# A change to a kernel

A Trainium2 kernel in Tile for eight cores. Each change is traced through the code before it is run; then its result is given, and at the end why.

## The inputs

From the reference program:

~~~python
kernel_name = 'mk_seq_preln_d1_jaxref_r8_0cb931'
~~~

The reference program's inputs, by name, type and shape, before any split over the cores:

~~~text
L0_attn_x: bfloat16 [4, 512, 128]
L0_attn_W_B: bfloat16 [128, 128]
L0_attn_b_B: bfloat16 [128]
L0_attn_W_C: bfloat16 [128, 128]
L0_attn_b_C: bfloat16 [128]
L0_attn_W_dt1: bfloat16 [128, 32]
L0_attn_b_dt1: bfloat16 [32]
L0_attn_W_dt2: bfloat16 [32, 128]
L0_attn_b_dt2: bfloat16 [128]
L0_attn_omega_base: bfloat16 [128]
L0_attn_D: bfloat16 [128]
L0_attn_W_out: bfloat16 [128, 128]
L0_attn_b_out: bfloat16 [128]
L0_ffn_Wr: bfloat16 [8, 128]
L0_ffn_W1: bfloat16 [8, 512, 128]
L0_ffn_W2: bfloat16 [8, 128, 512]
L0_ffn_W3: bfloat16 [8, 512, 128]
~~~

## The kernel

This version passes the check below.

~~~python
import math
import concourse.bass as bass
from concourse import mybir
ACT = mybir.ActivationFunctionType
ALU = mybir.AluOpType
AX = mybir.AxisListType
ET = mybir.EngineType
F32 = mybir.dt.float32
BF = mybir.dt.bfloat16
FH = mybir.dt.float16
I32 = mybir.dt.int32
GROUPS = [list(range(8))]
RANKS = ("core_a", "core_b", "hbm")
MAGIC = 12582912.0
NE = 8
CAP = 72
NS = 7 * CAP
def input_shard_spec():
    return {
        "L0_attn_x": (("core_a", "core_b"), None, None),
        "L0_ffn_W1": (RANKS, None, None),
        "L0_ffn_W2": (RANKS, None, None),
        "L0_ffn_W3": (RANKS, None, None),
    }
def kernel(tc, ins, outs):
    nc = tc.nc
    out = outs[0]
    P = 128
    def row(name):
        return ins[name][:].rearrange("(o n) -> o n", o=1)
    with tc.tile_pool(name="c", bufs=1) as cp, tc.tile_pool(name="w", bufs=4) as wp, \
            tc.tile_pool(name="ps", bufs=2, space=bass.MemoryType.PSUM) as pp, \
            tc.manual_schedule(engines={ET.PE, ET.DVE, ET.Activation, ET.Pool, ET.SP}):
        pid = nc.partition_id(engines=[ET.DVE, ET.PE])
        half = pid % 2
        def ps(tag, dt=F32):
            t = pp.tile([P, 512], F32, name="ps_" + tag, tag=tag)
            return t if dt == F32 else t[:].bitcast(dt)
        mm = nc.tensor.matmul
        def add(o, l, r):
            mm(o, l, r, start=False, stop=True, skip_group_check=True)
        def load(t, src):
            nc.sync.dma_start(out=t, in_=src)
        def col(name):
            return ins[name][:].rearrange("(n o) -> n o", o=1)
        xt = cp.tile([P, 2, 2, P], BF, name="xt")
        load(xt[:], ins["L0_attn_x"][0].rearrange("(c p t) d -> p c t d", c=2, p=P))
        wd1 = cp.tile([P, 32], BF, name="wd1")
        load(wd1[:], ins["L0_attn_W_dt1"][:, :])
        wd2 = cp.tile([32, P], BF, name="wd2")
        load(wd2[:], ins["L0_attn_W_dt2"][:, :])
        rows = cp.tile([1, 5, P], BF, name="rows")
        load(rows[:, 0], row("L0_attn_b_dt2"))
        load(rows[:, 1], row("L0_attn_b_B"))
        bd1 = cp.tile([32, 1], BF, name="bd1")
        load(bd1[:], col("L0_attn_b_dt1"))
        load(rows[:, 4], row("L0_attn_omega_base"))
        w13 = cp.tile([P, 2, 4, P], BF, name="w13")
        load(w13[:, 0], ins["L0_ffn_W1"][0].rearrange("(p b) d -> p b d", p=P))
        wb = cp.tile([P, P], BF, name="wb")
        load(wb[:], ins["L0_attn_W_B"][:, :])
        load(w13[:, 1], ins["L0_ffn_W3"][0].rearrange("(p b) d -> p b d", p=P))
        wr = cp.tile([NE, P], BF, name="wr")
        load(wr[:], ins["L0_ffn_Wr"][:, :])
        dcol = cp.tile([P, 2], BF, name="dcol")
        load(dcol[:, 0:1], col("L0_attn_D"))
        wo = cp.tile([P, P], BF, name="wo")
        load(wo[:], ins["L0_attn_W_out"][:, :])
        w2n = cp.tile([P, 512], BF, name="w2n")
        load(w2n[:], ins["L0_ffn_W2"][0])
        wc = cp.tile([P, P], BF, name="wc")
        load(wc[:], ins["L0_attn_W_C"][:, :])
        load(rows[:, 2], row("L0_attn_b_C"))
        load(rows[:, 3], row("L0_attn_b_out"))
        load(dcol[:, 1:2], col("L0_attn_b_out"))
        scr = cp.tile([P, 2], F32, name="scr")
        hpi = cp.tile([P, 1], F32, name="hpi")
        nc.vector.memset(hpi[:], math.pi / 2)
        nc.scalar.activation(out=scr[:, 0:1], in_=hpi[:], func=ACT.Softplus)
        nhalf = cp.tile([P, 2], F32, name="nhalf")
        nc.vector.memset(nhalf[:], -0.5)
        zer = cp.tile([1, 256], BF, name="zer")
        nc.vector.memset(zer[:], 0.0)
        onb = cp.tile([P, 512], BF, name="onb")
        nc.gpsimd.memset(onb[:], 1.0)
        onh = cp.tile([P, P], FH, name="onh")
        def diag(name, dt, one, n=P):
            t = cp.tile([P, P], dt, name=name)
            nc.gpsimd.affine_select(out=t[0:n, 0:n], in_=one[0:n, 0:n], pattern=[[-1, n]], base=0, channel_multiplier=1,
                                    compare_op=ALU.is_equal, fill=0.0)
            return t
        idb = diag("idb", BF, onb)
        nc.gpsimd.memset(onh[:], 1.0)
        idh = diag("idh", FH, onh)
        win = cp.tile([P, 2, 6, P], FH, name="win")
        nc.gpsimd.memset(win[:, :, 0:2], 1.0)
        nc.gpsimd.memset(win[:, :, 4:6], 0.0)
        for (j, b, base) in ((0, 2, 0), (0, 3, -1), (1, 2, 0), (1, 3, 0)):
            nc.gpsimd.affine_select(out=win[:, j, b], in_=onh[:], pattern=[[1, P]], base=base, channel_multiplier=-1,
                                    compare_op=ALU.is_ge, fill=0.0)
        tri, strict = win[:, 0, 2], win[:, 0, 3]
        iot = cp.tile([P, NS], FH, name="iot")
        nc.gpsimd.iota(iot[:], pattern=[[1, NS]], base=1, channel_multiplier=0, allow_small_or_imprecise_dtypes=True)
        sid = cp.tile([P, 7], F32, name="sid")
        nc.gpsimd.iota(sid[:], pattern=[[-CAP, 7]], base=6 * CAP + 1, channel_multiplier=1, allow_small_or_imprecise_dtypes=True)
        brow = cp.tile([1, 7], FH, name="brow")
        nc.gpsimd.iota(brow[:], pattern=[[-CAP, 7]], base=6 * CAP + 1, channel_multiplier=0, allow_small_or_imprecise_dtypes=True)
        def rsqrt(v, name):
            ve = cp.tile([P, 2], F32, name=name + "e")
            nc.vector.tensor_scalar(out=ve[:], in0=v, scalar1=1e-5, scalar2=None, op0=ALU.add)
            y = cp.tile([P, 2], F32, name=name)
            nc.gpsimd.tensor_tensor(out=y[:], in0=ve[:], in1=nhalf[:], op=ALU.pow)
            return y
        def busy(n, w=256):
            t = ps("t")
            for _ in range(n):
                mm(t[:, 0:w], onb[:, 0:P], onb[:, 0:w], start=True, stop=True)
        pv = ps("h", BF)
        nc.tensor.transpose(pv[0:32, 0:P], wd1[:], idb[:])
        wd1T = cp.tile([32, P], BF, name="wd1T")
        nc.scalar.copy(out=wd1T[:], in_=pv[0:32, 0:P])
        busy(2)
        pw = ps("h")
        mm(pw[:, 0:P], wd1T[:], wd2[:], start=True, stop=True)
        w12 = cp.tile([P, P], FH, name="w12")
        nc.scalar.copy(out=w12[:], in_=pw[:, 0:P])
        pom = ps("h")
        mm(pom[:, 0:P], onb[0:1, 0:P], rows[:, 4], start=True, stop=True)
        omc = cp.tile([P, P], FH, name="omc")
        nc.scalar.mul(omc[:], pom[:, 0:P], 1.0 / (2 * math.pi))
        w13T = cp.tile([P, 2, 512], BF, name="w13T")
        w2T = cp.tile([P, 512], BF, name="w2T")
        wall13 = cp.tile([P, NE, 2, 512], BF, name="wall13")
        wall2 = cp.tile([P, NE, 512], BF, name="wall2")
        def wtrans(j, tag):
            pt = ps(tag, BF)
            for b in range(4):
                src = w13[:, j, b] if j < 2 else w2n[:].rearrange("d (f b) -> d b f", b=4)[:, b]
                nc.tensor.transpose(pt[:, b * P:(b + 1) * P], src, idb[:])
            return pt[:, 0:512]
        woff = 2 - half * 2
        zbs = []
        for c in range(2):
            zb = ps("z")
            zbs.append(zb)
            mm(zb[:].rearrange("p (k t s) -> p k t s", k=2, t=2), onb[0:1, 0:P],
               rows[:, 0:2].unsqueeze(2).to_broadcast([1, 2, 2, P]), start=True, stop=True)
            add(zb[:, 0:256].rearrange("p (t s) -> p t s", t=2), bd1[:].to_broadcast([32, P]), wd2[:].unsqueeze(1).to_broadcast([32, 2, P]))
        pt1 = wtrans(0, "t")
        nc.scalar.copy(out=w13T[:, 0], in_=pt1)
        mv = cp.tile([P, 4, 2], F32, name="mv")
        xn = cp.tile([P, 2, 2, P], FH, name="xn")
        xnT = cp.tile([P, 2, 2, P], FH, name="xnT")
        st = cp.tile([P, 4, 6], F32, name="st")
        rstd = []
        for c in range(2):
            for k in (2 * c, 2 * c + 1):
                nc.vector.bn_stats(out=st[:, k], in_=xt[:, c, k % 2])
            for k in (2 * c, 2 * c + 1):
                nc.vector.bn_aggr(out=mv[:, k], in_=st[:, k])
            rstd.append(rsqrt(mv[:, 2 * c:2 * c + 2, 1], f"r{c}"))
        for c in range(2):
            pt = ps("t", FH)
            for t in range(2):
                k = 2 * c + t
                nc.vector.tensor_scalar(out=xn[:, c, t], in0=xt[:, c, t], scalar1=mv[:, k, 0:1], scalar2=rstd[c][:, t:t + 1],
                                        op0=ALU.subtract, op1=ALU.mult)
                nc.tensor.transpose(pt[:, t * P:(t + 1) * P], xn[:, c, t], idh[:])
            nc.scalar.copy(out=xnT[:, c].rearrange("p t f -> p (t f)"), in_=pt[:, 0:256])
            if c == 0:
                pt3 = wtrans(1, "m")
        nc.vector.tensor_copy(out=w13T[:, 1], in_=pt3)
        wst = cp.tile([NE, 6], F32, name="wst")
        nc.vector.bn_stats(out=wst[:], in_=wr[:])
        diagD = cp.tile([P, P], BF, name="diagD")
        nc.vector.tensor_tensor(out=diagD[:], in0=idb[:], in1=dcol[:, 0:1].to_broadcast([P, P]), op=ALU.mult)
        wmv = cp.tile([NE, 2], F32, name="wmv")
        nc.vector.bn_aggr(out=wmv[:], in_=wst[:])
        wrc = cp.tile([NE, P], FH, name="wrc")
        nc.vector.tensor_scalar(out=wrc[:], in0=wr[:], scalar1=wmv[:, 0:1], scalar2=None, op0=ALU.subtract)
        cs = cp.tile([P, 2, 2, 2, P], FH, name="cs")
        prd = cp.tile([P, 2, 2, 2, P], FH, name="prd")
        dw = cp.tile([P, 2, 2, P], FH, name="dw")
        con = cp.tile([P, 2, 2, P], FH, name="con")
        dt = cp.tile([P, 2, 2, P], FH, name="dt")
        kk = cp.tile([P, 2, 256], F32, name="kk")
        rr = cp.tile([P, 2, 2, P], F32, name="rr")
        ra = cp.tile([P, 2, 2, P], F32, name="ra")
        for c in range(2):
            zb = zbs[c]
            for t in range(2):
                add(zb[:, t * P:(t + 1) * P], xnT[:, c, t], w12[:])
            for t in range(2):
                add(zb[:, (2 + t) * P:(3 + t) * P], xnT[:, c, t], wb[:])
            nc.scalar.activation(out=dt[:, c].rearrange("p t s -> p (t s)"), in_=zb[:, 0:256], func=ACT.Softplus)
        xnTf = xnT[:].rearrange("p c t f -> p (c t f)")
        xtf = xt[:].rearrange("p c t f -> p (c t f)")
        own = xnTf[:, bass.ds(half * 256, 256)]
        pp1 = ps("t", BF)
        nc.tensor.transpose(pp1[:, 0:P], wo[:], idb[:])
        for j in range(2):
            nc.tensor.transpose(pp1[:, (j + 1) * P:(j + 2) * P], xtf[:, bass.ds(half * 256 + j * P, P)], idb[:])
        phs = []
        def phase(c):
            ph = ps("h")
            phs.append(ph)
            phv = ph[:, 0:256].rearrange("p (t s) -> p t s", t=2)
            if c:
                for t in range(2):
                    mm(phv, onh[:], dw[:, 0, t].unsqueeze(1).to_broadcast([P, 2, P]), start=t == 0, stop=True, skip_group_check=True)
            mm(phv, tri, dw[:, c, 0].unsqueeze(1).to_broadcast([P, 2, P]), start=c == 0, stop=True, skip_group_check=True)
            add(ph[:, 0:P], strict, dw[:, c, 1])
            add(ph[:, P:256], tri, dw[:, c, 1])
        def content(c):
            nc.vector.tensor_tensor(out=con[:, c].rearrange("p t s -> p (t s)"), in0=zbs[c][:, 256:512], in1=xn[:, c].rearrange("p t s -> p (t s)"), op=ALU.mult)
        def rnd(c):
            nc.vector.tensor_scalar(out=kk[:, c], in0=phs[c][:, 0:256], scalar1=MAGIC, scalar2=MAGIC, op0=ALU.add, op1=ALU.subtract)
        def rem(c):
            nc.vector.tensor_tensor(out=rr[:, c].rearrange("p t s -> p (t s)"), in0=phs[c][:, 0:256], in1=kk[:, c], op=ALU.subtract)
        def mag(c):
            nc.vector.tensor_scalar(out=ra[:, c].bitcast(I32), in0=rr[:, c].bitcast(I32), scalar1=0x7FFFFFFF, scalar2=None, op0=ALU.bitwise_and)
        for c in range(2):
            nc.vector.tensor_tensor(out=dw[:, c], in0=dt[:, c], in1=omc[:].unsqueeze(1).to_broadcast([P, 2, P]), op=ALU.mult)
            phase(c)
            if c == 0:
                wxT = cp.tile([P, 3, P], BF, name="wxT")
                nc.scalar.copy(out=wxT[:].rearrange("p k f -> p (k f)"), in_=pp1[:, 0:384])
                nc.scalar.activation(out=scr[:, 1:2], in_=dt[:, 1, 0, 0:1], func=ACT.Silu)
        pp2 = ps("m", FH)
        nc.tensor.transpose(pp2[:, 0:NE], wrc[:], idh[0:NE, 0:NE])
        wrT = cp.tile([P, 3, NE], FH, name="wrT")
        nc.scalar.copy(out=wrT[:, 0], in_=pp2[:, 0:NE])
        pcT = ps("t")
        mm(pcT[:, 0:256], rows[:, 2], onb[0:1, 0:256], start=True, stop=True)
        add(pcT[:, 0:256], wc[:], own)
        CT = cp.tile([P, 256], F32, name="CT")
        nc.scalar.copy(out=CT[:], in_=pcT[:, 0:256])
        pl = ps("z")
        py = ps("z")
        content(0)
        rnd(0)
        nc.vector.tensor_tensor(out=wrT[:, 1], in0=wrT[:, 0], in1=dcol[:, 0:1].to_broadcast([P, NE]), op=ALU.mult)
        rem(0)
        rnd(1)
        mag(0)
        rem(1)
        mag(1)
        content(1)
        for c in range(2):
            nc.scalar.activation(out=cs[:, c, :, 1], in_=rr[:, c], func=ACT.Sin, scale=6.283185)
            nc.scalar.activation(out=cs[:, c, :, 0], in_=ra[:, c], func=ACT.Sin, scale=-6.283185, bias=hpi[:])
        mm(py[:, 0:256].rearrange("p (j s) -> p j s", j=2), onb[0:1, 0:P], rows[:, 3].unsqueeze(1).to_broadcast([1, 2, P]), start=True, stop=True)
        add(py[:, 0:256], idb[:], xtf[:, bass.ds(half * 256, 256)])
        for j in range(2):
            add(py[:, j * P:(j + 1) * P], xnTf[:, bass.ds(half * 256 + j * P, P)], diagD[:])
        pp3 = ps("m")
        mm(pp3[:, 0:NE], wxT[:, 0], wrT[:, 0], start=True, stop=True)
        nc.scalar.copy(out=wrT[:, 2], in_=pp3[:, 0:NE])
        pt2 = wtrans(2, "t")
        nc.scalar.copy(out=w2T[:], in_=pt2)
        with tc.collective(replica_groups=GROUPS, shared_outs=[wall13[:], wall2[:]], sems=2) as cc:
            s0, s1 = cc.sems
            i0 = cc.remote_dma_broadcast_einops(wall13[:].rearrange("p r j f -> p r (j f)"), w13T[:].rearrange("p j f -> p (j f)"), remote_sem=s0, repeat="R p f -> S p R f")
            i1 = cc.remote_dma_broadcast_einops(wall2[:], w2T[:], remote_sem=s1, repeat="R p f -> S p R f")
            cc.wait_inc(s0, i0, acquire=[wall13[:]])
            cc.wait_inc(s1, i1, acquire=[wall2[:]])
        pmem = [ps("m") for _ in range(2)]
        for c in range(2):
            for t in range(2):
                nc.vector.tensor_tensor(out=prd[:, c, t], in0=cs[:, c, t], in1=con[:, c, t].unsqueeze(1).to_broadcast([P, 2, P]), op=ALU.mult)
                for j in range(2):
                    mm(pmem[j][:, 0:256], win[:, j].rearrange("p b m -> p (b m)")[:, bass.ds(woff * P + (2 * c + t) * P, P)],
                       prd[:, c, t].rearrange("p k s -> p (k s)"), start=(c + t == 0), stop=(c + t == 2))
            if c == 0:
                mm(pl[:, 0:16].rearrange("p (t e) -> p t e", t=2), dcol[:, 1:2].to_broadcast([P, P]), wrT[:, 0].unsqueeze(1).to_broadcast([P, 2, NE]), start=True, stop=True)
                for j in range(2):
                    add(pl[:, j * NE:(j + 1) * NE], wxT[:, 1 + j], wrT[:, 0])
                    add(pl[:, j * NE:(j + 1) * NE], xnTf[:, bass.ds(half * 256 + j * P, P)], wrT[:, 1])
        u = cp.tile([P, 2, 2, P], BF, name="u")
        csf = cs[:].rearrange("p c t k s -> p (c t k s)")
        for j in range(2):
            nc.vector.tensor_tensor(out=u[:, j].rearrange("p k s -> p (k s)"), in0=pmem[j][:, 0:256],
                                    in1=csf[:, bass.ds(half * 512 + j * 256, 256)], op=ALU.mult)
        prT = ps("t")
        retT = cp.tile([P, 2, P], BF, name="retT")
        for j in range(2):
            js = slice(j * P, (j + 1) * P)
            mm(prT[:, js], u[:, j, 0], idb[:], start=True, stop=False)
            mm(prT[:, js], u[:, j, 1], idb[:], start=False, stop=True)
        st2 = cp.tile([P, 2, 6], F32, name="st2")
        mv2 = cp.tile([P, 2, 2], F32, name="mv2")
        for j in range(2):
            js = slice(j * P, (j + 1) * P)
            nc.vector.tensor_tensor(out=retT[:, j], in0=prT[:, js], in1=CT[:, js], op=ALU.mult)
            add(pl[:, j * NE:(j + 1) * NE], retT[:, j], wrT[:, 2])
            add(py[:, js], retT[:, j], wo[:])
        plv = pl[:, 0:16].rearrange("p (t e) -> p t e", t=2)
        nc.vector.bn_stats(out=st2[:, 0], in_=py[:, 0:P])
        mo = cp.tile([P, 2], F32, name="mo")
        nc.vector.tensor_reduce(out=mo[:], in_=plv[:, :, 1:NE], op=ALU.max, axis=AX.X)
        nc.vector.bn_stats(out=st2[:, 1], in_=py[:, P:256])
        msk = cp.tile([P, 2, 7], FH, name="msk")
        nc.vector.tensor_tensor(out=msk[:], in0=plv[:, :, 1:NE], in1=mo[:].unsqueeze(2).to_broadcast([P, 2, 7]), op=ALU.is_equal)
        pk = ps("h")
        pkv = pk[:, 0:14].rearrange("p (t e) -> p t e", t=2)
        mm(pkv, onh[0:1, :], brow[:].unsqueeze(1).to_broadcast([1, 2, 7]), start=True, stop=True)
        for (a, t, s) in ((strict, 0, 0), (onh[:], 1, 0), (strict, 1, 1)):
            add(pkv[:, t], a, msk[:, s])
        for j in range(2):
            nc.vector.bn_aggr(out=mv2[:, j], in_=st2[:, j])
        yr = rsqrt(mv2[:, :, 1], "r2")
        sp = cp.tile([P, 2, 7], F32, name="sp")
        nc.vector.tensor_tensor(out=sp[:], in0=pkv, in1=msk[:], op=ALU.mult)
        ma = cp.tile([P, 2], F32, name="ma")
        nc.vector.tensor_tensor(out=ma[:], in0=plv[:, :, 0], in1=mo[:], op=ALU.max)
        pos = cp.tile([P, 2], F32, name="pos")
        nc.vector.tensor_reduce(out=pos[:], in_=sp[:], op=ALU.max, axis=AX.X)
        xn2 = cp.tile([P, 2, P], FH, name="xn2")
        xn2T = cp.tile([P, 256], FH, name="xn2T")
        pm = cp.tile([P, 2, NS], FH, name="pm")
        for t in range(2):
            nc.vector.tensor_scalar(out=pm[:, t], in0=iot[:], scalar1=pos[:, t:t + 1], scalar2=None, op0=ALU.is_equal)
        pt = ps("t", FH)
        nb = cp.tile([P, 1], F32, name="nb")
        nc.vector.scalar_tensor_tensor(out=nb[:], in0=mv2[:, 1, 0:1], scalar=-1.0, in1=yr[:, 1:2], op0=ALU.mult, op1=ALU.mult)
        nc.vector.tensor_scalar(out=xn2[:, 0], in0=py[:, 0:P], scalar1=mv2[:, 0, 0:1], scalar2=yr[:, 0:1], op0=ALU.subtract, op1=ALU.mult)
        nc.scalar.activation(out=xn2[:, 1], in_=py[:, P:256], func=ACT.Identity, scale=yr[:, 1:2], bias=nb[:])
        for t in range(2):
            nc.tensor.transpose(pt[:, t * P:(t + 1) * P], xn2[:, t], idh[:])
        nc.scalar.copy(out=xn2T[:], in_=pt[:, 0:256])
        lsh = cp.tile([P, 2, NE], F32, name="lsh")
        nc.vector.tensor_tensor(out=lsh[:], in0=plv, in1=ma[:].unsqueeze(2).to_broadcast([P, 2, NE]), op=ALU.subtract)
        lsc = cp.tile([P, 2, NE], F32, name="lsc")
        nc.vector.tensor_tensor(out=lsc[:], in0=lsh[:], in1=yr[:].unsqueeze(2).to_broadcast([P, 2, NE]), op=ALU.mult)
        th = cp.tile([P, 2, NE], F32, name="th")
        acc0 = ps("m")
        accr = ps("m")
        xs = cp.tile([P, 7, CAP], FH, name="xs")
        xsf = xs[:].rearrange("p e c -> p (e c)")
        pmT = cp.tile([P, 7, 256], FH, name="pmT")
        F4 = 4 * CAP
        hq = {}
        obs = {}
        def up0(qq):
            p1, p3 = ps("z"), ps("h")
            for pz, m in ((p1, 0), (p3, 1)):
                for j in range(2):
                    b = (2 * qq + j) * P
                    mm(pz[:, j * 256:(j + 1) * 256], wall13[:, 0, m, b:b + P], xn2T[:], start=True, stop=True)
            sl_ = wp.tile([P, 512], BF, name="sl_")
            nc.scalar.activation(out=sl_[:], in_=p1[:], func=ACT.Silu)
            hh = wp.tile([P, 512], BF, name="hh")
            nc.vector.tensor_tensor(out=hh[:], in0=p3[:], in1=sl_[:], op=ALU.mult)
            hq["0%d" % qq] = hh
        def down0(qq):
            hh = hq["0%d" % qq]
            for j in range(2):
                b = (2 * qq + j) * P
                for t in range(2):
                    add(acc0[:, t * P:(t + 1) * P], hh[:, j * 256 + t * P: j * 256 + (t + 1) * P], wall2[:, 0, b:b + P])
        def up(e):
            p1, p3 = ps("z"), ps("h")
            for pz, m in ((p1, 0), (p3, 1)):
                for b in range(4):
                    mm(pz[:, b * CAP:(b + 1) * CAP], wall13[:, e, m, b * P:(b + 1) * P], xs[:, 7 - e], start=True, stop=True)
            sl_ = wp.tile([P, 512], BF, name="sl_")
            nc.scalar.activation(out=sl_[:, 0:F4], in_=p1[:, 0:F4], func=ACT.Silu)
            hh = wp.tile([P, 512], BF, name="hh")
            nc.vector.tensor_tensor(out=hh[:, 0:F4], in0=p3[:, 0:F4], in1=sl_[:, 0:F4], op=ALU.mult)
            hq[e] = hh
        def down(e):
            hh = hq[e]
            po = ps("t")
            for b in range(4):
                mm(po[0:CAP, 0:P], hh[:, b * CAP:(b + 1) * CAP], wall2[:, e, b * P:(b + 1) * P], start=b == 0, stop=b == 3)
            ob = wp.tile([P, P], BF, name="ob")
            nc.scalar.copy(out=ob[0:CAP, :], in_=po[0:CAP, 0:P])
            obs[e] = ob
        def back(e):
            for t in range(2):
                add(accr[:, t * P:(t + 1) * P], pmT[0:CAP, e - 1, t * P:(t + 1) * P], obs[e][0:CAP, :])
        def slots(e):
            nc.vector.tensor_scalar(out=pmT[:, e - 1], in0=pbs[:], scalar1=sid[:, e - 1:e], scalar2=None, op0=ALU.is_equal)
        dp = cp.tile([P, 2, P], FH, name="dp")
        for t in range(2):
            nc.vector.tensor_scalar(out=dp[:, t], in0=idh[:], scalar1=pos[:, t:t + 1], scalar2=None, op0=ALU.mult)
        pb = ps("t")
        for t in range(2):
            mm(pb[:, t * P:(t + 1) * P], onh[:], dp[:, t], start=True, stop=True)
        pbs = cp.tile([P, 256], FH, name="pbs")
        nc.vector.tensor_copy(out=pbs[:], in_=pb[:, 0:256])
        px = ps("t")
        H = 4 * CAP
        for t in range(2):
            mm(px[:, 0:NS], xn2[:, t], pm[:, t], start=t == 0, stop=t == 1)
        nc.scalar.activation(out=th[:], in_=lsc[:], func=ACT.Tanh, scale=0.5)
        nc.scalar.copy(out=xsf[:, NS - H:NS], in_=px[:, NS - H:NS])
        for ac in (acc0, accr):
            mm(ac[:, 0:256], zer[0:1, 0:P], zer[:], start=True, stop=True)
        for e in (1, 2):
            slots(e)
        tp = cp.tile([P, 2, NE], F32, name="tp")
        nc.vector.tensor_scalar(out=tp[:], in0=th[:], scalar1=1.0, scalar2=None, op0=ALU.add)
        tm = cp.tile([P, 2, NE], F32, name="tm")
        nc.vector.tensor_scalar(out=tm[:], in0=th[:], scalar1=-1.0, scalar2=1.0, op0=ALU.mult, op1=ALU.add)
        slots(3)
        tr = cp.tile([P, 2, NE], F32, name="tr")
        nc.vector.reciprocal(out=tr[:], in_=tm[:])
        slots(4)
        ex = cp.tile([P, 2, NE], F32, name="ex")
        nc.vector.tensor_tensor(out=ex[:], in0=tp[:], in1=tr[:], op=ALU.mult)
        up0(0)
        nc.scalar.copy(out=xsf[:, 0:NS - H], in_=px[:, 0:NS - H])
        x1 = cp.tile([P, 2, P], F32, name="x1")
        nc.scalar.copy(out=x1[:].rearrange("p t d -> p (t d)"), in_=py[:, 0:256])
        up0(1)
        slots(5)
        es = cp.tile([P, 2], F32, name="es")
        nc.vector.tensor_reduce(out=es[:], in_=ex[:], op=ALU.add, axis=AX.X)
        em = cp.tile([P, 2], F32, name="em")
        nc.vector.tensor_reduce(out=em[:], in_=ex[:, :, 1:NE], op=ALU.max, axis=AX.X)
        slots(6)
        den = cp.tile([P, 2], F32, name="den")
        nc.vector.tensor_tensor(out=den[:], in0=em[:], in1=ex[:, :, 0], op=ALU.add)
        den2 = cp.tile([P, 2], F32, name="den2")
        rden = cp.tile([P, 2], F32, name="rden")
        g0 = cp.tile([P, 2], F32, name="g0")
        g1 = cp.tile([P, 2], F32, name="g1")
        y = cp.tile([P, 2, P], F32, name="y")
        for e in range(1, 8):
            up(e)
            if e == 1:
                down0(0)
            elif e == 2:
                down0(1)
            else:
                down(e - 2)
            if e > 4:
                back(e - 4)
            if e == 1:
                nc.vector.scalar_tensor_tensor(out=den2[:], in0=es[:], scalar=1e-9, in1=den[:], op0=ALU.mult, op1=ALU.max)
                slots(7)
            if e == 2:
                nc.vector.reciprocal(out=rden[:], in_=den2[:])
            if e == 3:
                nc.vector.tensor_tensor(out=g0[:], in0=ex[:, :, 0], in1=rden[:], op=ALU.mult)
                nc.vector.tensor_tensor(out=g1[:], in0=em[:], in1=rden[:], op=ALU.mult)
        for t in range(2):
            nc.vector.scalar_tensor_tensor(out=y[:, t], in0=acc0[:, t * P:(t + 1) * P], scalar=g0[:, t:t + 1], in1=x1[:, t], op0=ALU.mult, op1=ALU.add)
        down(6)
        back(4)
        down(7)
        back(5)
        back(6)
        back(7)
        yo = cp.tile([P, 2, P], BF, name="yo")
        for t in range(2):
            nc.vector.scalar_tensor_tensor(out=yo[:, t], in0=accr[:, t * P:(t + 1) * P], scalar=g1[:, t:t + 1], in1=y[:, t], op0=ALU.mult, op1=ALU.add)
        every = cp.tile([P, 8, 256], BF, name="every")
        with tc.collective(replica_groups=GROUPS, shared_outs=[every[:]], sems=1) as cc:
            (recv,) = cc.sems
            inc = cc.remote_dma_broadcast_einops(every[:], yo[:].rearrange("p t d -> p (t d)"), remote_sem=recv, repeat="R p f -> S p R f")
            cc.wait_inc(recv, inc, acquire=[every[:]])
        nc.sync.dma_start(out=out[:, :, :].rearrange("b s d -> (b s d)").rearrange("(r p f) -> p r f", r=8, p=P), in_=every[:])
~~~

## The check

Each version is built for the chip and then run in the instruction-level simulator with its race detector on. The run must end, and the outputs must be finite and agree with the reference within bounds. A version can fail by a data race, a semaphore race, a deadlock, NaN or inf, wrong values, a read of memory that it has not written, or a refusal by the build. The simulator fills memory that was never written with NaN and refuses most reads of bytes that still belong to an earlier tile. Tile gives a tile its slot at its first write; tiles of one tag take their slots in the order in which the code first writes them, while other ready work may be reordered; a deadlock over slots is found when the kernel is built.

## Change 1, to the kernel above

~~~diff
--- before.py
+++ after.py
@@ -30,9 +30,8 @@
         return ins[name][:].rearrange("(o n) -> o n", o=1)
     with tc.tile_pool(name="c", bufs=1) as cp, tc.tile_pool(name="w", bufs=4) as wp, \
             tc.tile_pool(name="ps", bufs=2, space=bass.MemoryType.PSUM) as pp, \
+            tc.tile_pool(name="p1", bufs=1, space=bass.MemoryType.PSUM) as p1, \
             tc.manual_schedule(engines={ET.PE, ET.DVE, ET.Activation, ET.Pool, ET.SP}):
-        pid = nc.partition_id(engines=[ET.DVE, ET.PE])
-        half = pid % 2
         def ps(tag, dt=F32):
             t = pp.tile([P, 512], F32, name="ps_" + tag, tag=tag)
             return t if dt == F32 else t[:].bitcast(dt)
@@ -45,33 +44,33 @@
             return ins[name][:].rearrange("(n o) -> n o", o=1)
         xt = cp.tile([P, 2, 2, P], BF, name="xt")
         load(xt[:], ins["L0_attn_x"][0].rearrange("(c p t) d -> p c t d", c=2, p=P))
+        w13 = cp.tile([P, 2, 4, P], BF, name="w13")
+        load(w13[:, 0], ins["L0_ffn_W1"][0].rearrange("(p b) d -> p b d", p=P))
         wd1 = cp.tile([P, 32], BF, name="wd1")
         load(wd1[:], ins["L0_attn_W_dt1"][:, :])
-        wd2 = cp.tile([32, P], BF, name="wd2")
-        load(wd2[:], ins["L0_attn_W_dt2"][:, :])
-        rows = cp.tile([1, 5, P], BF, name="rows")
-        load(rows[:, 0], row("L0_attn_b_dt2"))
-        load(rows[:, 1], row("L0_attn_b_B"))
-        bd1 = cp.tile([32, 1], BF, name="bd1")
-        load(bd1[:], col("L0_attn_b_dt1"))
-        load(rows[:, 4], row("L0_attn_omega_base"))
-        w13 = cp.tile([P, 2, 4, P], BF, name="w13")
-        load(w13[:, 0], ins["L0_ffn_W1"][0].rearrange("(p b) d -> p b d", p=P))
+        load(w13[:, 1], ins["L0_ffn_W3"][0].rearrange("(p b) d -> p b d", p=P))
+        wz = cp.tile([33, 2, P], BF, name="wz")
+        bz = cp.tile([33, 1], BF, name="bz")
+        load(wz[0:32, 0], ins["L0_attn_W_dt2"][:, :])
+        load(bz[0:32, :], col("L0_attn_b_dt1"))
+        load(wz[32:33, 0], row("L0_attn_b_dt2"))
+        load(wz[32:33, 1], row("L0_attn_b_B"))
+        rows = cp.tile([1, 3, P], BF, name="rows")
         wb = cp.tile([P, P], BF, name="wb")
         load(wb[:], ins["L0_attn_W_B"][:, :])
-        load(w13[:, 1], ins["L0_ffn_W3"][0].rearrange("(p b) d -> p b d", p=P))
+        load(rows[:, 0], row("L0_attn_omega_base"))
         wr = cp.tile([NE, P], BF, name="wr")
         load(wr[:], ins["L0_ffn_Wr"][:, :])
         dcol = cp.tile([P, 2], BF, name="dcol")
         load(dcol[:, 0:1], col("L0_attn_D"))
         wo = cp.tile([P, P], BF, name="wo")
         load(wo[:], ins["L0_attn_W_out"][:, :])
+        wc = cp.tile([P, P], BF, name="wc")
+        load(wc[:], ins["L0_attn_W_C"][:, :])
+        load(rows[:, 1], row("L0_attn_b_C"))
+        load(rows[:, 2], row("L0_attn_b_out"))
         w2n = cp.tile([P, 512], BF, name="w2n")
         load(w2n[:], ins["L0_ffn_W2"][0])
-        wc = cp.tile([P, P], BF, name="wc")
-        load(wc[:], ins["L0_attn_W_C"][:, :])
-        load(rows[:, 2], row("L0_attn_b_C"))
-        load(rows[:, 3], row("L0_attn_b_out"))
         load(dcol[:, 1:2], col("L0_attn_b_out"))
         scr = cp.tile([P, 2], F32, name="scr")
         hpi = cp.tile([P, 1], F32, name="hpi")
@@ -79,9 +78,14 @@
         nc.scalar.activation(out=scr[:, 0:1], in_=hpi[:], func=ACT.Softplus)
         nhalf = cp.tile([P, 2], F32, name="nhalf")
         nc.vector.memset(nhalf[:], -0.5)
-        zer = cp.tile([1, 256], BF, name="zer")
+        nc.vector.memset(wz[0:32, 1], 0.0)
+        nc.vector.memset(bz[32:33, :], 1.0)
+        zer = cp.tile([1, 512], BF, name="zer")
         nc.vector.memset(zer[:], 0.0)
-        onb = cp.tile([P, 512], BF, name="onb")
+        win = cp.tile([P, 2, 6, P], FH, name="win")
+        nc.vector.memset(win[:, :, 0:2], 1.0)
+        nc.vector.memset(win[:, :, 4:6], 0.0)
+        onb = cp.tile([P, 256], BF, name="onb")
         nc.gpsimd.memset(onb[:], 1.0)
         onh = cp.tile([P, P], FH, name="onh")
         def diag(name, dt, one, n=P):
@@ -92,9 +96,6 @@
         idb = diag("idb", BF, onb)
         nc.gpsimd.memset(onh[:], 1.0)
         idh = diag("idh", FH, onh)
-        win = cp.tile([P, 2, 6, P], FH, name="win")
-        nc.gpsimd.memset(win[:, :, 0:2], 1.0)
-        nc.gpsimd.memset(win[:, :, 4:6], 0.0)
         for (j, b, base) in ((0, 2, 0), (0, 3, -1), (1, 2, 0), (1, 3, 0)):
             nc.gpsimd.affine_select(out=win[:, j, b], in_=onh[:], pattern=[[1, P]], base=base, channel_multiplier=-1,
                                     compare_op=ALU.is_ge, fill=0.0)
@@ -111,43 +112,34 @@
             y = cp.tile([P, 2], F32, name=name)
             nc.gpsimd.tensor_tensor(out=y[:], in0=ve[:], in1=nhalf[:], op=ALU.pow)
             return y
-        def busy(n, w=256):
-            t = ps("t")
+        idle = p1.tile([P, 512], F32, name="idle")
+        def busy(n, w=128):
             for _ in range(n):
-                mm(t[:, 0:w], onb[:, 0:P], onb[:, 0:w], start=True, stop=True)
+                mm(idle[:, 0:w], onb[:, 0:P], onb[:, 0:w], start=True, stop=True)
+        busy(1)
+        pid = nc.partition_id(engines=[ET.DVE, ET.PE])
+        half = pid % 2
+        woff = 2 - half * 2
+        w13T = cp.tile([P, 2, 512], BF, name="w13T")
+        w2T = cp.tile([P, 512], BF, name="w2T")
+        wall13 = cp.tile([P, NE, 2, 512], BF, name="wall13")
+        wall2 = cp.tile([P, NE, 512], BF, name="wall2")
+        def wtrans(j):
+            pt = ps("t", BF)
+            for b in range(4):
+                src = w13[:, j, b] if j < 2 else w2n[:].rearrange("d (f b) -> d b f", b=4)[:, b]
+                nc.tensor.transpose(pt[:, b * P:(b + 1) * P], src, idb[:])
+            return pt[:, 0:512]
+        nc.scalar.copy(out=w13T[:, 0], in_=wtrans(0))
         pv = ps("h", BF)
         nc.tensor.transpose(pv[0:32, 0:P], wd1[:], idb[:])
         wd1T = cp.tile([32, P], BF, name="wd1T")
         nc.scalar.copy(out=wd1T[:], in_=pv[0:32, 0:P])
-        busy(2)
+        nc.scalar.copy(out=w13T[:, 1], in_=wtrans(1))
         pw = ps("h")
-        mm(pw[:, 0:P], wd1T[:], wd2[:], start=True, stop=True)
+        mm(pw[:, 0:P], wd1T[:], wz[0:32, 0], start=True, stop=True)
         w12 = cp.tile([P, P], FH, name="w12")
         nc.scalar.copy(out=w12[:], in_=pw[:, 0:P])
-        pom = ps("h")
-        mm(pom[:, 0:P], onb[0:1, 0:P], rows[:, 4], start=True, stop=True)
-        omc = cp.tile([P, P], FH, name="omc")
-        nc.scalar.mul(omc[:], pom[:, 0:P], 1.0 / (2 * math.pi))
-        w13T = cp.tile([P, 2, 512], BF, name="w13T")
-        w2T = cp.tile([P, 512], BF, name="w2T")
-        wall13 = cp.tile([P, NE, 2, 512], BF, name="wall13")
-        wall2 = cp.tile([P, NE, 512], BF, name="wall2")
-        def wtrans(j, tag):
-            pt = ps(tag, BF)
-            for b in range(4):
-                src = w13[:, j, b] if j < 2 else w2n[:].rearrange("d (f b) -> d b f", b=4)[:, b]
-                nc.tensor.transpose(pt[:, b * P:(b + 1) * P], src, idb[:])
-            return pt[:, 0:512]
-        woff = 2 - half * 2
-        zbs = []
-        for c in range(2):
-            zb = ps("z")
-            zbs.append(zb)
-            mm(zb[:].rearrange("p (k t s) -> p k t s", k=2, t=2), onb[0:1, 0:P],
-               rows[:, 0:2].unsqueeze(2).to_broadcast([1, 2, 2, P]), start=True, stop=True)
-            add(zb[:, 0:256].rearrange("p (t s) -> p t s", t=2), bd1[:].to_broadcast([32, P]), wd2[:].unsqueeze(1).to_broadcast([32, 2, P]))
-        pt1 = wtrans(0, "t")
-        nc.scalar.copy(out=w13T[:, 0], in_=pt1)
         mv = cp.tile([P, 4, 2], F32, name="mv")
         xn = cp.tile([P, 2, 2, P], FH, name="xn")
         xnT = cp.tile([P, 2, 2, P], FH, name="xnT")
@@ -159,7 +151,16 @@
             for k in (2 * c, 2 * c + 1):
                 nc.vector.bn_aggr(out=mv[:, k], in_=st[:, k])
             rstd.append(rsqrt(mv[:, 2 * c:2 * c + 2, 1], f"r{c}"))
-        for c in range(2):
+        cc_ = tc.collective(replica_groups=GROUPS, shared_outs=[wall13[:], wall2[:]], sems=2)
+        cc = cc_.__enter__()
+        s0, s1 = cc.sems
+        i0 = cc.remote_dma_broadcast_einops(wall13[:].rearrange("p r j f -> p r (j f)"), w13T[:].rearrange("p j f -> p (j f)"), remote_sem=s0, repeat="R p f -> S p R f")
+        zbs = []
+        for c in range(2):
+            zb = ps("z")
+            zbs.append(zb)
+            mm(zb[:].rearrange("p (k t s) -> p k t s", k=2, t=2), bz[:].to_broadcast([33, P]),
+               wz[:].unsqueeze(2).to_broadcast([33, 2, 2, P]), start=True, stop=True)
             pt = ps("t", FH)
             for t in range(2):
                 k = 2 * c + t
@@ -167,13 +168,12 @@
                                         op0=ALU.subtract, op1=ALU.mult)
                 nc.tensor.transpose(pt[:, t * P:(t + 1) * P], xn[:, c, t], idh[:])
             nc.scalar.copy(out=xnT[:, c].rearrange("p t f -> p (t f)"), in_=pt[:, 0:256])
-            if c == 0:
-                pt3 = wtrans(1, "m")
-        nc.vector.tensor_copy(out=w13T[:, 1], in_=pt3)
+        pom = ps("h")
+        mm(pom[:, 0:P], onb[0:1, 0:P], rows[:, 0], start=True, stop=True)
+        omc = cp.tile([P, P], FH, name="omc")
+        nc.vector.tensor_scalar(out=omc[:], in0=pom[:, 0:P], scalar1=1.0 / (2 * math.pi), scalar2=None, op0=ALU.mult)
         wst = cp.tile([NE, 6], F32, name="wst")
         nc.vector.bn_stats(out=wst[:], in_=wr[:])
-        diagD = cp.tile([P, P], BF, name="diagD")
-        nc.vector.tensor_tensor(out=diagD[:], in0=idb[:], in1=dcol[:, 0:1].to_broadcast([P, P]), op=ALU.mult)
         wmv = cp.tile([NE, 2], F32, name="wmv")
         nc.vector.bn_aggr(out=wmv[:], in_=wst[:])
         wrc = cp.tile([NE, P], FH, name="wrc")
@@ -193,6 +193,9 @@
             for t in range(2):
                 add(zb[:, (2 + t) * P:(3 + t) * P], xnT[:, c, t], wb[:])
             nc.scalar.activation(out=dt[:, c].rearrange("p t s -> p (t s)"), in_=zb[:, 0:256], func=ACT.Softplus)
+        nc.scalar.activation(out=scr[:, 1:2], in_=dt[:, 1, 0, 0:1], func=ACT.Silu)
+        diagD = cp.tile([P, P], BF, name="diagD")
+        nc.gpsimd.tensor_tensor(out=diagD[:], in0=idb[:], in1=dcol[:, 0:1].to_broadcast([P, P]), op=ALU.mult)
         xnTf = xnT[:].rearrange("p c t f -> p (c t f)")
         xtf = xt[:].rearrange("p c t f -> p (c t f)")
         own = xnTf[:, bass.ds(half * 256, 256)]
@@ -211,8 +214,8 @@
             mm(phv, tri, dw[:, c, 0].unsqueeze(1).to_broadcast([P, 2, P]), start=c == 0, stop=True, skip_group_check=True)
             add(ph[:, 0:P], strict, dw[:, c, 1])
             add(ph[:, P:256], tri, dw[:, c, 1])
-        def content(c):
-            nc.vector.tensor_tensor(out=con[:, c].rearrange("p t s -> p (t s)"), in0=zbs[c][:, 256:512], in1=xn[:, c].rearrange("p t s -> p (t s)"), op=ALU.mult)
+        def content(c, eng):
+            eng.tensor_tensor(out=con[:, c].rearrange("p t s -> p (t s)"), in0=zbs[c][:, 256:512], in1=xn[:, c].rearrange("p t s -> p (t s)"), op=ALU.mult)
         def rnd(c):
             nc.vector.tensor_scalar(out=kk[:, c], in0=phs[c][:, 0:256], scalar1=MAGIC, scalar2=MAGIC, op0=ALU.add, op1=ALU.subtract)
         def rem(c):
@@ -222,64 +225,59 @@
         for c in range(2):
             nc.vector.tensor_tensor(out=dw[:, c], in0=dt[:, c], in1=omc[:].unsqueeze(1).to_broadcast([P, 2, P]), op=ALU.mult)
             phase(c)
-            if c == 0:
-                wxT = cp.tile([P, 3, P], BF, name="wxT")
-                nc.scalar.copy(out=wxT[:].rearrange("p k f -> p (k f)"), in_=pp1[:, 0:384])
-                nc.scalar.activation(out=scr[:, 1:2], in_=dt[:, 1, 0, 0:1], func=ACT.Silu)
-        pp2 = ps("m", FH)
-        nc.tensor.transpose(pp2[:, 0:NE], wrc[:], idh[0:NE, 0:NE])
-        wrT = cp.tile([P, 3, NE], FH, name="wrT")
-        nc.scalar.copy(out=wrT[:, 0], in_=pp2[:, 0:NE])
         pcT = ps("t")
-        mm(pcT[:, 0:256], rows[:, 2], onb[0:1, 0:256], start=True, stop=True)
+        mm(pcT[:, 0:256], rows[:, 1], onb[0:1, 0:256], start=True, stop=True)
         add(pcT[:, 0:256], wc[:], own)
-        CT = cp.tile([P, 256], F32, name="CT")
-        nc.scalar.copy(out=CT[:], in_=pcT[:, 0:256])
-        pl = ps("z")
-        py = ps("z")
-        content(0)
+        content(0, nc.gpsimd)
+        content(1, nc.gpsimd)
+        pmem = p1.tile([P, 512], F32, name="pmem", tag="m")
+        mm(pmem[:], zer[0:1, 0:P], zer[:], start=True, stop=True)
         rnd(0)
-        nc.vector.tensor_tensor(out=wrT[:, 1], in0=wrT[:, 0], in1=dcol[:, 0:1].to_broadcast([P, NE]), op=ALU.mult)
         rem(0)
         rnd(1)
         mag(0)
         rem(1)
         mag(1)
-        content(1)
         for c in range(2):
             nc.scalar.activation(out=cs[:, c, :, 1], in_=rr[:, c], func=ACT.Sin, scale=6.283185)
             nc.scalar.activation(out=cs[:, c, :, 0], in_=ra[:, c], func=ACT.Sin, scale=-6.283185, bias=hpi[:])
-        mm(py[:, 0:256].rearrange("p (j s) -> p j s", j=2), onb[0:1, 0:P], rows[:, 3].unsqueeze(1).to_broadcast([1, 2, P]), start=True, stop=True)
+        pl = ps("z")
+        py = ps("z")
+        mm(py[:, 0:256].rearrange("p (j s) -> p j s", j=2), onb[0:1, 0:P], rows[:, 2].unsqueeze(1).to_broadcast([1, 2, P]), start=True, stop=True)
         add(py[:, 0:256], idb[:], xtf[:, bass.ds(half * 256, 256)])
         for j in range(2):
             add(py[:, j * P:(j + 1) * P], xnTf[:, bass.ds(half * 256 + j * P, P)], diagD[:])
-        pp3 = ps("m")
-        mm(pp3[:, 0:NE], wxT[:, 0], wrT[:, 0], start=True, stop=True)
-        nc.scalar.copy(out=wrT[:, 2], in_=pp3[:, 0:NE])
-        pt2 = wtrans(2, "t")
-        nc.scalar.copy(out=w2T[:], in_=pt2)
-        with tc.collective(replica_groups=GROUPS, shared_outs=[wall13[:], wall2[:]], sems=2) as cc:
-            s0, s1 = cc.sems
-            i0 = cc.remote_dma_broadcast_einops(wall13[:].rearrange("p r j f -> p r (j f)"), w13T[:].rearrange("p j f -> p (j f)"), remote_sem=s0, repeat="R p f -> S p R f")
-            i1 = cc.remote_dma_broadcast_einops(wall2[:], w2T[:], remote_sem=s1, repeat="R p f -> S p R f")
-            cc.wait_inc(s0, i0, acquire=[wall13[:]])
-            cc.wait_inc(s1, i1, acquire=[wall2[:]])
-        pmem = [ps("m") for _ in range(2)]
+        pp2 = ps("h", FH)
+        nc.tensor.transpose(pp2[:, 0:NE], wrc[:], idh[0:NE, 0:NE])
+        wrT = cp.tile([P, 3, NE], FH, name="wrT")
+        nc.scalar.copy(out=wrT[:, 0], in_=pp2[:, 0:NE])
+        wxT = cp.tile([P, 3, P], BF, name="wxT")
+        nc.scalar.copy(out=wxT[:].rearrange("p k f -> p (k f)"), in_=pp1[:, 0:384])
+        CT = cp.tile([P, 256], F32, name="CT")
+        nc.scalar.copy(out=CT[:], in_=pcT[:, 0:256])
         for c in range(2):
             for t in range(2):
                 nc.vector.tensor_tensor(out=prd[:, c, t], in0=cs[:, c, t], in1=con[:, c, t].unsqueeze(1).to_broadcast([P, 2, P]), op=ALU.mult)
                 for j in range(2):
-                    mm(pmem[j][:, 0:256], win[:, j].rearrange("p b m -> p (b m)")[:, bass.ds(woff * P + (2 * c + t) * P, P)],
-                       prd[:, c, t].rearrange("p k s -> p (k s)"), start=(c + t == 0), stop=(c + t == 2))
-            if c == 0:
-                mm(pl[:, 0:16].rearrange("p (t e) -> p t e", t=2), dcol[:, 1:2].to_broadcast([P, P]), wrT[:, 0].unsqueeze(1).to_broadcast([P, 2, NE]), start=True, stop=True)
-                for j in range(2):
-                    add(pl[:, j * NE:(j + 1) * NE], wxT[:, 1 + j], wrT[:, 0])
-                    add(pl[:, j * NE:(j + 1) * NE], xnTf[:, bass.ds(half * 256 + j * P, P)], wrT[:, 1])
+                    add(pmem[:, j * 256:(j + 1) * 256], win[:, j].rearrange("p b m -> p (b m)")[:, bass.ds(woff * P + (2 * c + t) * P, P)],
+                        prd[:, c, t].rearrange("p k s -> p (k s)"))
+        nc.vector.tensor_tensor(out=wrT[:, 1], in0=wrT[:, 0], in1=dcol[:, 0:1].to_broadcast([P, NE]), op=ALU.mult)
+        pp3 = ps("h")
+        mm(pp3[:, 0:NE], wxT[:, 0], wrT[:, 0], start=True, stop=True)
+        nc.scalar.copy(out=wrT[:, 2], in_=pp3[:, 0:NE])
+        nc.scalar.copy(out=w2T[:], in_=wtrans(2))
+        i1 = cc.remote_dma_broadcast_einops(wall2[:], w2T[:], remote_sem=s1, repeat="R p f -> S p R f")
+        cc.wait_inc(s0, i0, acquire=[wall13[:]])
+        cc.wait_inc(s1, i1, acquire=[wall2[:]])
+        cc_.__exit__(None, None, None)
+        mm(pl[:, 0:16].rearrange("p (t e) -> p t e", t=2), dcol[:, 1:2].to_broadcast([P, P]), wrT[:, 0].unsqueeze(1).to_broadcast([P, 2, NE]), start=True, stop=True)
+        for j in range(2):
+            add(pl[:, j * NE:(j + 1) * NE], wxT[:, 1 + j], wrT[:, 0])
+            add(pl[:, j * NE:(j + 1) * NE], xnTf[:, bass.ds(half * 256 + j * P, P)], wrT[:, 1])
         u = cp.tile([P, 2, 2, P], BF, name="u")
         csf = cs[:].rearrange("p c t k s -> p (c t k s)")
         for j in range(2):
-            nc.vector.tensor_tensor(out=u[:, j].rearrange("p k s -> p (k s)"), in0=pmem[j][:, 0:256],
+            nc.vector.tensor_tensor(out=u[:, j].rearrange("p k s -> p (k s)"), in0=pmem[:, j * 256:(j + 1) * 256],
                                     in1=csf[:, bass.ds(half * 512 + j * 256, 256)], op=ALU.mult)
         prT = ps("t")
         retT = cp.tile([P, 2, P], BF, name="retT")
@@ -333,22 +331,23 @@
         lsc = cp.tile([P, 2, NE], F32, name="lsc")
         nc.vector.tensor_tensor(out=lsc[:], in0=lsh[:], in1=yr[:].unsqueeze(2).to_broadcast([P, 2, NE]), op=ALU.mult)
         th = cp.tile([P, 2, NE], F32, name="th")
-        acc0 = ps("m")
-        accr = ps("m")
+        acc = p1.tile([P, 512], F32, name="acc", tag="m")
+        acc0, accr = acc[:, 0:256], acc[:, 256:512]
         xs = cp.tile([P, 7, CAP], FH, name="xs")
         xsf = xs[:].rearrange("p e c -> p (e c)")
         pmT = cp.tile([P, 7, 256], FH, name="pmT")
         F4 = 4 * CAP
+        mm(acc[:], zer[0:1, 0:P], zer[:], start=True, stop=True)
         hq = {}
         obs = {}
         def up0(qq):
-            p1, p3 = ps("z"), ps("h")
-            for pz, m in ((p1, 0), (p3, 1)):
+            pa, p3 = ps("z"), ps("h")
+            for pz, m in ((pa, 0), (p3, 1)):
                 for j in range(2):
                     b = (2 * qq + j) * P
                     mm(pz[:, j * 256:(j + 1) * 256], wall13[:, 0, m, b:b + P], xn2T[:], start=True, stop=True)
             sl_ = wp.tile([P, 512], BF, name="sl_")
-            nc.scalar.activation(out=sl_[:], in_=p1[:], func=ACT.Silu)
+            nc.scalar.activation(out=sl_[:], in_=pa[:], func=ACT.Silu)
             hh = wp.tile([P, 512], BF, name="hh")
             nc.vector.tensor_tensor(out=hh[:], in0=p3[:], in1=sl_[:], op=ALU.mult)
             hq["0%d" % qq] = hh
@@ -359,12 +358,12 @@
                 for t in range(2):
                     add(acc0[:, t * P:(t + 1) * P], hh[:, j * 256 + t * P: j * 256 + (t + 1) * P], wall2[:, 0, b:b + P])
         def up(e):
-            p1, p3 = ps("z"), ps("h")
-            for pz, m in ((p1, 0), (p3, 1)):
+            pa, p3 = ps("z"), ps("h")
+            for pz, m in ((pa, 0), (p3, 1)):
                 for b in range(4):
                     mm(pz[:, b * CAP:(b + 1) * CAP], wall13[:, e, m, b * P:(b + 1) * P], xs[:, 7 - e], start=True, stop=True)
             sl_ = wp.tile([P, 512], BF, name="sl_")
-            nc.scalar.activation(out=sl_[:, 0:F4], in_=p1[:, 0:F4], func=ACT.Silu)
+            nc.scalar.activation(out=sl_[:, 0:F4], in_=pa[:, 0:F4], func=ACT.Silu)
             hh = wp.tile([P, 512], BF, name="hh")
             nc.vector.tensor_tensor(out=hh[:, 0:F4], in0=p3[:, 0:F4], in1=sl_[:, 0:F4], op=ALU.mult)
             hq[e] = hh
@@ -395,8 +394,6 @@
             mm(px[:, 0:NS], xn2[:, t], pm[:, t], start=t == 0, stop=t == 1)
         nc.scalar.activation(out=th[:], in_=lsc[:], func=ACT.Tanh, scale=0.5)
         nc.scalar.copy(out=xsf[:, NS - H:NS], in_=px[:, NS - H:NS])
-        for ac in (acc0, accr):
-            mm(ac[:, 0:256], zer[0:1, 0:P], zer[:], start=True, stop=True)
         for e in (1, 2):
             slots(e)
         tp = cp.tile([P, 2, NE], F32, name="tp")
~~~

### Trace

1. The hunks in order.
 - Pools: new PSUM pool `p1` with `bufs=1`; `pid`/`half` move down.
 - Loads: `wd2`, `bd1` and two rows of `rows` become `wz [33,2,P]` and `bz [33,1]`; `rows` shrinks to three rows; the load order changes.
 - Memsets: `wz[0:32, 1]`, `bz[32:33]` and a wider `zer [1,512]`; `win` fills move from Pool to DVE; `onb` narrows to 256 columns.
 - Warm-up: `busy` writes a private tile `idle`.
 - Transposes: `wtrans` loses its tag argument; W1 and W3 go through tag "t".
 - Collective: opened with `__enter__` early, `i0` sent there, `i1` and both waits later, then `__exit__`.
 - `zb` seeds: one K=33 matmul replaces two matmuls. `pom` and `omc` move, `omc` to DVE.
 - `diagD` moves to Pool; the dummy Silu moves.
 - `content(c, eng)` is called with `nc.gpsimd`.
 - `pmem` becomes one bank under tag "m" of `p1`, zero-seeded; `wrT`, `wxT` and `CT` move; `pl` is filled later.
 - `acc` becomes one bank of `p1`, tag "m", seeded right after it is created; the old seeds go. Inner names `p1` become `pa`.

2. PSUM space. `pp` has tags t, h and z at two slots each: 6 banks. No line writes `ps("m")` any more: `pmem` and `acc` come from `p1.tile(... tag="m")`, and `wtrans` uses only "t". `p1` holds `idle` (1) and "m" (1). 6 + 2 = 8 banks, exactly the eight per partition, so space is not refused.

3. Does the name `p1` shadow the pool? `up0` and `up` previously bound `p1` locally; both now write `pa, p3 = ps("z"), ps("h")`, and the activations read `pa`. The outer `p1` is used only by `.tile`. Names are consistent.

4. The `zb` seed. Stationary `bz[:].to_broadcast([33, P])`, moving `wz[:].unsqueeze(2).to_broadcast([33, 2, 2, P])`. Rows 0 to 31 of k=0 hold W_dt2, multiplied by b_dt1; row 32 multiplies `bz[32]=1` by b_dt2. For k=1, rows 0 to 31 hold the 0.0 from `memset(wz[0:32, 1])` and row 32 holds b_B. Thus columns 0:256 get b_dt1·W_dt2 + b_dt2 and columns 256:512 get b_B, the old sums. Each of the four regions of `wz` and both of `bz` has a writer under that name. Partition 32 is a quadrant start. The output is 512 fp32, one bank.

5. Shrunk buffers. `rows` indices 0, 1, 2 are omega, b_C, b_out; the readers are `rows[:, 0]` for `pom`, `rows[:, 1]` for `pcT`, `rows[:, 2]` for `py`. They match. `onb` is read at most to column 256 (`onb[0:1, 0:256]`); `busy` uses `w=128`. `zer` is read at 0:128 and at full 512 for `pmem` and `acc`. All inside their tiles.

6. `idle` is written by one matmul with `start=True` and read by nobody; no stale bytes are consumed. `woff` is defined after `half`, before its use in the `pmem` loop.

7. `diagD` on Pool: `in0=idb[:]`, `in1=dcol[:, 0:1].to_broadcast`, output `cp.tile`. All three are SBUF. `idb` was made on Pool across matching partitions, and each Q7 core reads its own 16. Legal for that engine.

8. `content(0, nc.gpsimd)`. The function body is `eng.tensor_tensor(out=con[:, c]..., in0=zbs[c][:, 256:512], in1=xn[:, c]..., op=ALU.mult)`. Which memory holds `zbs[c]`? `zb = ps("z")`, and `ps` allocates from `pp`, opened with `space=bass.MemoryType.PSUM`. So at c=0 the Pool instruction has a PSUM operand of 256 fp32 per partition, and at c=1 the same. Before the change the engine was `nc.vector`, which may read PSUM. The Trainium skill's PSUM Partial Sum Buffer page states that GpSimd can neither read nor write PSUM, and that an operation on it with a PSUM operand is rejected by the compiler's verifier. No copy to SBUF stands between: `zbs[c]` is passed directly. This line is met whatever the schedule, and the failure is one of construction, not of timing.

9. Remaining places, briefly. Is `py` stuck for a "z" slot? Its first write comes after the Softplus and `content` reads of `zbs[0]` in the code, and those depend on nothing later on PE, so no cycle shows. `pl` is created before `py` but first written later; slots follow first writes, so `py` and `pl` take the two in turn, and `plv` reads follow.

10. "h" tags up to `pp3`: `pv`, `pw`, `pom`, `phs[0]`, `phs[1]`, `pp2`, `pp3`. `pp2` needs `phs[0]` freed by `rem(0)`, which precedes it in code and waits on PE work already issued. "t": `pp1` and `pcT` are both live until the `wxT` and `CT` copies; `wtrans(2)` comes after those copies. No cycle here.

11. `pmem` as one bank: `mm(pmem[:], zer..., start=True)` sets all 512 columns to zero with the bits set, and both column halves then only `add`. No second `start` clears the other half's bits. `acc` under the same tag waits for the `u` reads, which precede its seed. The sums hold.

12. The collective: `i0` follows both `w13T` copies in code, and `i1` follows the `w2T` copy; each send keeps its own semaphore and its own wait. Compute between `__enter__` and `__exit__` depends on builder code that is not printed, so no finding rests on it.

13. Weighing. The bank total, the K=33 seed, the shared accumulators and the renumbered rows close. The one certain fault is the pair of `content` calls giving `nc.gpsimd` the PSUM tile `zbs[c]`, which is illegal on every schedule and is met when the kernel is built, before any value or race could matter. The forecast is a refusal by the build over the Pool engine's PSUM operand.

Verdict before the run: the build refuses it (chance of passing: 2 in 100).

### Result

The version was refused by the build.

~~~text
ValueError: I-289 (InstTensorTensor): ins[0], tensor 'ps_z_223', is in PSUM, which the Pool engine (nc.gpsimd) cannot read or write, and the compiler refuses it. Issue this instruction on nc.vector or nc.scalar, or give it a tensor in SBUF
~~~

## Trying a fix

Step 8 found this fault. The message's `ins[0]` is `zbs[c][:, 256:512]`, `ps_z_223` is a tile from `ps("z")`, and I-289 is likely the first `content` instruction. Both calls need an engine that reads PSUM; `nc.vector`, used before the change, is one.

~~~diff
--- before.py
+++ after.py
@@ -229,6 +229,6 @@
         mm(pcT[:, 0:256], rows[:, 1], onb[0:1, 0:256], start=True, stop=True)
         add(pcT[:, 0:256], wc[:], own)
-        content(0, nc.gpsimd)
-        content(1, nc.gpsimd)
+        content(0, nc.vector)
+        content(1, nc.vector)
         pmem = p1.tile([P, 512], F32, name="pmem", tag="m")
         mm(pmem[:], zer[0:1, 0:P], zer[:], start=True, stop=True)
~~~

DVE may read `zbs[c]`, and each call has one PSUM input; the only other moved Pool arithmetic, `diagD`, stays in SBUF. Both `content` calls precede the first write of `py`, so the "z" slots are freed in order, and no tile is added to the 8 banks. The remaining risk is the collective held open across compute, which the refusal may have hidden; the accumulators and K=33 seed recount correctly. Chance of passing: 80 in 100.

The patched version passed the check.

The run confirms that both `content` calls on `nc.vector` pass the check, with the collective held open across compute; it was not run on a chip. The patch cures the fault. It gives up one part of the change, `content` on Pool beside DVE's rounding. Pool's other instructions, `diagD` among them, use tiles from `cp`, so no further place needs mending. No hunk was run alone, so none is proven by itself.

## Why change 1 failed

The deciding rule is that GpSimd has no PSUM access. It comes from the message, and the Trainium skill's PSUM page states the same. Before the change the identical operand was safe because `content` was fixed to `nc.vector`, which may read PSUM and here takes only one PSUM input, `xn` being in SBUF.

On a chip. The build refuses this version, so no program exists and nothing reaches a chip.

The trace in hindsight. Step 8 decided it, and its finding holds. Step 2's bank count recounts correctly: three tags at two slots are 6, `idle` and "m" add 2, total 8. Step 12 drew no finding on the work between `__enter__` and `__exit__`, because the builder code for it is not printed. The refusal settles none of the other doubts, but the patched version keeps the K=33 seed, the one-bank `pmem` and `acc`, the Pool `diagD` and the early collective, and passed with them. It also keeps the `py` matmuls where the change put them, so step 9's slot order, `py` first written before `pl`, was built and run.

To carry over. When a change moves an elementwise instruction to `nc.gpsimd`, directly or by passing the engine in as an argument, trace every operand back to the pool that allocated it and check that none is in PSUM.
